# A change to a kernel

A Trainium2 kernel in raw Bass. Each change is traced through the code before it is run; then its result is given, and at the end why.

## The inputs

From the reference program:

~~~python
kernel_name = 'mk_metaformer_d1_conv_nchw256_r2_0886f8'
~~~

The reference program's inputs, by name, type and shape:

~~~text
x: float32 [16, 128, 32, 32]
L0_conv_w_qkv: float32 [768, 128]
L0_conv_w_out: float32 [128, 256]
L0_conv_b_out: float32 [128]
L0_ffn_Wr: float32 [128, 8]
L0_ffn_br: float32 [8]
L0_ffn_W1: float32 [8, 128, 128]
L0_ffn_b1: float32 [8, 128]
L0_ffn_g1: float32 [8, 128]
L0_ffn_be1: float32 [8, 128]
L0_ffn_m1: float32 [8, 128]
L0_ffn_v1: float32 [8, 128]
L0_ffn_W2: float32 [8, 128, 128]
L0_ffn_b2: float32 [8, 128]
L0_ffn_g2: float32 [8, 128]
L0_ffn_be2: float32 [8, 128]
L0_ffn_m2: float32 [8, 128]
L0_ffn_v2: float32 [8, 128]
L0_ffn_Wo: float32 [8, 128, 128]
L0_ffn_bo: float32 [8, 128]
~~~

## The kernel

This version passes the check below. Parts that the changes do not touch are left out, as marked.

~~~python
from contextlib import ExitStack
import numpy as np
import concourse.bass as bass
from concourse import mybir
F32 = mybir.dt.float32
F32R = mybir.dt.float32r
ALU = mybir.AluOpType
ACT = mybir.ActivationFunctionType
AX = mybir.AxisListType
IMAGES, C, SIDE = 16, 128, 32
PIXELS = SIDE * SIDE
CHUNKS = PIXELS // 128
HEADS, HEAD_DIM = 8, 32
LATENT = HEADS * HEAD_DIM
EXPERTS, HIDDEN = 8, 128
BANK = 512
LN_C_EPS, LN_T_EPS, BN_EPS = 1e-6, 1e-5, 1e-3
G1, V1, B1, M1, BE1, G2, V2, B2, M2, BE2 = range(10)
S1, T1, S2 = range(3)
MINUS_HALF, BN_EPS_K, ONE_C, MINUS_ONE = range(4)
CONSTANTS = {MINUS_HALF: -0.5, BN_EPS_K: BN_EPS, ONE_C: 1.0 / C, MINUS_ONE: -1.0}
TWO_MEAN, DIFFERENCE, SQUARES, BETWEEN, MINUS_MEAN, WITHIN, VARIANCE = range(7)
SHIFT, RSTD = range(2)
# ... lines 24 to 27 left out
def at(t, n):
    return isinstance(t, int) and t == n
def metaformer_kernel(nc, x, w_qkv, w_out, b_out, Wr, br, W1, W2, Wo, small, bo, ident_in, heads_in, out):
# ... lines 31 to 42 left out
    with ExitStack() as ctx:
        def sb(name, shape, dt=F32):
            return ctx.enter_context(nc.sbuf_tensor(name, shape, dt))
        def sem(name):
            return ctx.enter_context(nc.semaphore(name))
        psum = ctx.enter_context(nc.psum_tensor("psum", [128, 8, BANK], F32))
# ... lines 49 to 52 left out
        ident = sb("ident", [128, 128])
# ... lines 54 to 56 left out
        bo_sb = sb("bo_sb", [EXPERTS, C])
        bo_full = sb("bo_full", [EXPERTS, C])
# ... lines 59 to 61 left out
        route_all = sb("route_all", [128, EXPERTS, PIXELS])
        def as_tokens(n):
            return route_all[:, n].rearrange("p (n c) -> p n c", n=CHUNKS)
        heads = sb("heads", [128, 128])
        wqkv_sb = sb("wqkv_sb", [128, 6, C])
        wout_sb = sb("wout_sb", [C, LATENT])
        bout_sb = sb("bout_sb", [C, 1])
        wkT_hi = sb("wkT_hi", [C, LATENT], F32R)
        wkT_lo = sb("wkT_lo", [C, LATENT], F32R)
        w_raw = sb("w_raw", [128, 3, EXPERTS, 128])
# ... lines 72 to 74 left out
        cols = sb("cols", [HIDDEN, 3, EXPERTS])
        minus_mean = sb("minus_mean", [128, 128])
        xT = sb("xT", [128, CHUNKS, C])
        x1T = sb("x1T", [128, CHUNKS, C])
        ln_wait = sb("ln_wait", [128, CHUNKS])
# ... lines 80 to 82 left out
        x_res = [sb(f"x_res{p}", [C, PIXELS]) for p in range(2)]
        sb("spacer", [128, 56])
        xn_hi = [sb(f"xn_hi{p}", [C, PIXELS], F32R) for p in range(2)]
        xn_lo = [sb(f"xn_lo{p}", [C, PIXELS], F32R) for p in range(2)]
        ek = [route_all[:, j] for j in (0, 1)]
        ekT = route_all[:, 2:4].rearrange("p e (n d) -> p (e n) d", d=LATENT)
        negmax = sb("negmax", [128, 2])
        rawmax = sb("rawmax", [128, 2, 2])
        sums = [sb(f"sums{p}", [128, 2]) for p in range(2)]
        rsum = sb("rsum", [128, 2])
        gT = sb("gT", [C, LATENT])
# ... lines 94 to 99 left out
        rows = sb("rows", [128, 2 * PIXELS])
# ... lines 101 to 103 left out
        p_tok, p_chan, p_k, p_e, p_g = banks(0, 2), banks(2, 2), banks(4, 2), banks(6, 1), banks(7, 1)
        k_out = [p_k, p_tok]
        p_late = banks(6, 2)
        e_out = [p_e, p_tok[:, 0:BANK], p_tok[:, BANK:PIXELS], p_e]
        ident_loaded, small_loaded = sem("ident_loaded"), sem("small_loaded")
# ... lines 109 to 115 stand in the diff
        res_loaded = [sem(f"res_loaded{p}") for p in range(2)]
        x1_stored = [sem(f"x1_stored{p}") for p in range(2)]
        rows_stored, rows_loaded = [sem(f"rows_stored{p}") for p in range(2)], sem("rows_loaded")
        rows_turned, rows_moved = sem("rows_turned"), sem("rows_moved")
# ... lines 120 to 126 stand in the diff
        k_done, tx_done, y_done = sem("k_done"), sem("tx_done"), sem("y_done")
        m_done, mx_done, e_done, g_done = sem("m_done"), sem("mx_done"), sem("e_done"), sem("g_done")
        x1t_done, last_turned = sem("x1t_done"), sem("last_turned")
        exp_done, m_hi_done = sem("exp_done"), sem("m_hi_done")
        e_moved, xn_hi_done = sem("e_moved"), sem("xn_hi_done")
        copy1_done, copy2_done = sem("copy1_done"), sem("copy2_done")
# ... lines 133 to 165 left out
        routeT = sb("routeT", [EXPERTS, PIXELS])
        route_rows = heads[0:EXPERTS * CHUNKS, :]
        bias_out = x1T[:].rearrange("p n c -> p (n c)")
        sb("spacer_experts", [128, 104])
        xs_in = [sb(f"xs_in{p}", [C, PIXELS]) for p in range(2)]
        xs_hi = [sb(f"xs_hi{p}", [C, PIXELS], F32R) for p in range(2)]
        xs_lo = [sb(f"xs_lo{p}", [C, PIXELS], F32R) for p in range(2)]
        h1_hi = [sb(f"h1_hi{p}", [HIDDEN, PIXELS], F32R) for p in range(2)]
        h1_lo = [sb(f"h1_lo{p}", [HIDDEN, PIXELS], F32R) for p in range(2)]
        z2_early = [sb(f"z2_early{p}", [HIDDEN, PIXELS])[:] for p in range(2)] + [
            t[:].rearrange("p n c -> p (n c)") for t in (feat, xn2T)]
        feat_most = sb("feat_most", [C, PIXELS])
        h2w = [w_raw[:, p].rearrange("p e h -> p (e h)") for p in range(3)] + [feat_most[:]]
        h2_hi = [sb(f"h2_hi{p}", [HIDDEN, PIXELS], F32R) for p in range(2)] + xn_hi
        h2_lo = [sb(f"h2_lo{p}", [HIDDEN, PIXELS], F32R) for p in range(2)] + xn_lo
        x_in = [route_all[:, 6], route_all[:, 7], z2_early[0], z2_early[1]]
        x_tokens = [xT[:], as_tokens(4), xs_in[1][:].rearrange("p (n c) -> p n c", c=C), as_tokens(5)]
        x1_tokens = [x1T[:], w_raw[:, 2]]
# ... lines 184 to 190 stand in the diff
        route_loaded = [sem(f"route_loaded{e}") for e in range(EXPERTS)]
        x1_loaded = [sem(f"x1_loaded{p}") for p in range(2)]
        out_stored = [sem(f"out_stored{p}") for p in range(2)]
# ... lines 194 to 200 left out
        t2_ready, wo_t2_done, bo_full_done = sem("t2_ready"), sem("wo_t2_done"), sem("bo_full_done")
# ... lines 202 to 204 left out
        def slots(engine, slot, begin=BRIDGED):
# ... lines 206 to 219 left out
        def _(sp):
            sp.dma_start(ident[:], ident_in).then_inc(ident_loaded, 16)
            sp.dma_start(x_in[0][:, 0:BANK], x[0][:, 0:BANK]).then_inc(x0_loaded, 16)
            sp.dma_start(x_in[0][:, BANK:PIXELS], x[0][:, BANK:PIXELS]).then_inc(in_loaded[0], 16)
# ... lines 224 to 230 stand in the diff
            sp.dma_start(wr_sb[:], Wr).then_inc(expert_w, 16)
            sp.dma_start(br_sb[:], br).then_inc(expert_w, 16)
            for k, w in enumerate((W1, W2, Wo)):
                sp.dma_start(w_raw[:, k], w.rearrange("e c h -> c e h")).then_inc(expert_w, 16)
            for u in (2, 3):
                sp.dma_start(x_in[u], x[u]).then_inc(in_loaded[u], 16)
            def load_rows(b):
                wait(sp, xs_made, b)
                sp.dma_start(rows[:].rearrange("p (k c) -> p k c", k=2),
                             rows_dram[b + 4].rearrange("o (k c) -> o k c", k=3)[:, 0:3:2, :].to_broadcast([128, 2, PIXELS])
# ... lines 241 to 244 left out
            def step(t, r, s, n, a, c, f, d):
                p = r % 2
                q = 1 - p
                store_rows(t, p)
                if a:
                    sp.wait_ge(rows_stored[p], stored_count(t, p))
                    wait(sp, x_scaled, t)
                    if at(t, 0):
                        sp.wait_ge(by_head_done, 2)
                    if not isinstance(t, int):
                        sp.wait_ge(w_split, 2)
                    sp.dma_start(rstd_rows(t), rows_dram[t, 0:1, PIXELS:2 * PIXELS].to_broadcast([128, PIXELS])).then_inc(r_loaded, 16)
                if not isinstance(t, int) or t >= 2:
                    sp.wait_ge(x1_stored[p], 8 * t - 8 * p)
                if not isinstance(t, int) or t + 4 < IMAGES:
                    sp.wait_ge(xn_lo_done, t + 1)
                    wait(sp, y_moved, t)
                    sp.dma_start(x_in[r], x[t + 4]).then_inc(in_loaded[r], 16)
                if at(t, IMAGES - 4):
                    sp.wait_ge(rows_stored[0], stored_count(4, 0))
                    sp.wait_ge(x1_stored[0], 16)
                    sp.wait_ge(by_head_done, 2)
                    load_rows(0)
                    sp.dma_start(xs_in[0][:], x1_dram[0]).then_inc(xs_loaded[0], 16)
                if at(t, IMAGES - 1):
                    sp.wait_ge(rows_stored[1], stored_count(5, 1))
                    sp.wait_ge(x1_stored[1], 16)
                    sp.wait_ge(g_done, IMAGES - 1)
                    sp.dma_start(xs_in[1][:], x1_dram[1]).then_inc(xs_loaded[1], 16)
# ... lines 274 to 291 left out
            for e in (4, 3, 5, 6, 7):
                sp.dma_start(route_all[:, e, :], route_dram[e:e + 1, :].to_broadcast([128, PIXELS])).then_inc(route_loaded[e], 16)
# ... lines 294 to 298 left out
            def load(b, p):
                sp.wait_ge(xs_lo_done, b - 1)
                sp.wait_ge(xs_hi_done, b - 1)
                sp.dma_start(xs_in[p][:], x1_dram[b]).then_inc(xs_loaded[p], 16)
# ... lines 303 to 313 left out
            for n, px in enumerate(LAST_PIECES):
# ... lines 315 to 319 left out
        def _(pe):
            def step(t, r, s, n, a, c, f, d):
                p = r % 2
                q = 1 - p
# ... lines 324 to 336 stand in the diff
                    pe.wait_ge(w1_shifted, 1)
                    pe.wait_ge(cols_done, 1)
                    spread_scales(p_chan, S2)
# ... lines 340 to 342 left out
                if f:
                    pe.wait_ge(x1_done, t - 1)
                    turn(p_chan, lambda n: x_res[p][:, 128 * n:128 * (n + 1)]).then_inc(x1t_done, 1)
# ... lines 346 to 351 left out
                if c:
                    pe.wait_ge(y_moved, t)
                    for j in range(2):
                        mm = pe.matmul(p_g[:, 256:384], wqkv_sb[:, j, :], y_sb[:, j, :], start=j == 0, stop=j == 1)
                    mm.then_inc(m_done, 1)
# ... lines 357 to 360 left out
                if c:
                    pe.wait_ge(m_lo_done, t)
                    wait(pe, copy2_done, t - 1)
# ... lines 364 to 378 stand in the diff
                pe.wait_ge(exp_done, exponentials)
# ... lines 380 to 389 stand in the diff
                        mm = pe.matmul(p_g[32 * h:32 * (h + 1), 128 * j:128 * (j + 1)],
                                       gT[:, 128 * j + 32 * h:128 * j + 32 * (h + 1)],
                                       by_head[:, j, 128 * h:128 * (h + 1)], start=True, stop=True)
                mm.then_inc(y_done, 1)
            def add_m(q):
                for n in range(2):
                    px = slice(BANK * n, BANK * (n + 1))
                    pe.matmul(p_chan[:, px], mT_hi[:], xn_hi[q][:, px], start=True, stop=False)
                    pe.matmul(p_chan[:, px], mT_hi[:], xn_lo[q][:, px], start=False, stop=False)
                    mm = pe.matmul(p_chan[:, px], mT_lo[:], xn_hi[q][:, px], start=False, stop=True)
                mm.then_inc(mx_done, 1)
            def turn_rows(t, k, bank):
                pe.wait_ge(ln_done, t + 3)
                wait(pe, rows_moved, t + 1)
                if bank is p_e and not at(t, -1):
                    pe.wait_ge(e_moved, 4 * t + 4)
                pe.transpose(bank[0:3 * CHUNKS, 384:512],
                             norms[:, k].rearrange("p f k n -> p (f k n)")[:, CHUNKS:4 * CHUNKS], ident[:]).then_inc(rows_turned, 1)
            def keep_running(count):
                for _ in range(count):
                    pe.matmul(p_late[:, 0:128], minus_mean[:], minus_mean[:], start=True, stop=True)
            def spread_scales(dst, col):
                for e in range(EXPERTS):
                    mm = pe.transpose(dst[:, 128 * e:128 * (e + 1)], cols[:, col, e:e + 1].to_broadcast([128, 128]), ident[:])
# ... lines 414 to 423 stand in the diff
                pe.wait_ge(by_head_moved, 2)
                for e in range(EXPERTS):
                    mm = pe.matmul(p_g[0:EXPERTS, 256:384], t2_diag[:].rearrange("p e f -> p (e f)")[:, 8 * e:8 * (e + 1)],
                                   w_raw[:, 2, e, :], start=e == 0, stop=e == EXPERTS - 1)
                mm.then_inc(wo_t2_done, 1)
            def turn(dst, chunk):
                return turn_part(dst, 128, chunk)
            def turn_part(dst, rows, chunk, first=0, last=CHUNKS):
                for n in range(first, last):
                    mm = pe.transpose(dst[0:rows, 128 * n:128 * (n + 1)], chunk(n), ident[:])
                return mm
            def k_half(t, p, j):
                half = slice(128 * j, 128 * (j + 1))
                if j == 0:
                    if at(t, 0):
                        pe.wait_ge(xn0_lo_done, 1)
                        pe.wait_ge(copy1_done, 1)
                        pe.wait_ge(wk_moved, 1)
                    else:
                        pe.wait_ge(xn_lo_done, t + 1)
                        pe.wait_ge(copy1_done, min(t + 3, IMAGES) if isinstance(t, int) else t + 3)
                for n in range(2):
                    px = slice(BANK * n, BANK * (n + 1))
                    if at(t, 0) and (j, n) == (0, 1):
                        pe.wait_ge(xn_lo_done, 1)
                    for w, xs in ((wkT_hi, xn_hi), (wkT_lo, xn_hi), (wkT_hi, xn_lo)):
                        mm = pe.matmul(k_out[j][:, px], w[:, half], xs[p][:, px],
                                       start=w is wkT_hi and xs is xn_hi, stop=xs is xn_lo)
                    mm.then_inc(k_done, 1)
            def turn_e(t, i):
# ... lines 454 to 458 left out
                for n in range(2):
                    chunk = 2 * i + n
                    for j in range(2):
                        mm = pe.transpose(e_out[i][:, 256 * n + 128 * j:256 * n + 128 * (j + 1)],
                                          ek[j][:, 128 * chunk:128 * (chunk + 1)], ident[:])
                mm.then_inc(e_done, 1)
            def add_g(t, r, i):
                pe.wait_ge(e_moved, 4 * t + i + 1)
                if at(t, 0) and i == 0:
                    pe.wait_ge(bo_full_done, 1)
                for n in range(2):
                    chunk = 2 * i + n
                    mm = pe.matmul(p_g[:, 0:LATENT], x_tokens[r][:, chunk, :], ekT[:, chunk, :],
                                   start=chunk == 0, stop=chunk == CHUNKS - 1)
                if i == 3:
                    mm.then_inc(g_done, 1)
            def layer(dst, which, e, hi, lo, first, last):
                for w, part in ((w_hi, hi), (w_lo, hi), (w_hi, lo)):
                    for n in range(2):
                        px = slice(BANK * n, BANK * (n + 1))
                        mm = pe.matmul(dst[:, px], w[:, which, e, :], part[:, px],
                                       start=first and w is w_hi and part is hi, stop=last and part is lo, skip_group_check=True)
                return mm
            def half_layer1(dst, s, n):
                px = slice(BANK * n, BANK * (n + 1))
                for w, part in ((w_hi, xs_hi[0]), (w_lo, xs_hi[0]), (w_hi, xs_lo[0])):
                    mm = pe.matmul(dst[:, px], w[:, 0, s, :], part[:, px], start=w is w_hi and part is xs_hi[0],
                                   stop=part is xs_lo[0], skip_group_check=True)
                return mm
            def half_layer2(n):
                px = slice(BANK * n, BANK * (n + 1))
                for w, part in ((w_hi, h1_hi[0]), (w_lo, h1_hi[0]), (w_hi, h1_lo[0])):
                    mm = pe.matmul(z2[:, px], w[:, 1, 0, :], part[:, px], start=w is w_hi and part is h1_hi[0],
                                   stop=part is h1_lo[0], skip_group_check=True)
                return mm
# ... lines 494 to 511 left out
            def layer3(s, k, image):
# ... lines 513 to 519 left out
                if isinstance(s, int) and s == SLOTS - 1 + L3_LAG:
                    for n in range(2):
                        px = slice(BANK * n, BANK * (n + 1))
                        pe.wait_ge(last_low_done, n + 1)
                        for w, part in ((w_hi, h2_hi), (w_lo, h2_hi), (w_hi, h2_lo)):
                            mm = pe.matmul(y[:, px], w[:, 2, e, :], part[r][:, px], start=False, stop=part is h2_lo,
                                           skip_group_check=True)
                        mm.then_inc(l3_done, 1)
# ... lines 528 to 530 left out
            keep_running(6)
            pe.wait_ge(ident_loaded, 16)
            pe.wait_ge(x0_loaded, 16)
            turn_part(p_k, 128, lambda n: x_in[0][:, 128 * n:128 * (n + 1)], 0, 4).then_inc(x0_turned, 1)
# ... lines 535 to 545 stand in the diff
            mm.then_inc(wkT_done, 1)
            pe.wait_ge(ln_done, 1)
# ... lines 548 to 555 stand in the diff
            pe.wait_ge(g_moved, IMAGES)
            heads_out()
            pe.wait_ge(x1_done, IMAGES - 1)
            half_layer1(p_k, 1, 0)
            half_layer1(p_k, 1, 1).then_inc(l1_done, 1)
            pe.wait_ge(y_moved, IMAGES)
            turn_rows(IMAGES, 0, p_g)
            for j in range(2):
                mm = pe.matmul(p_g[:, 256:384], wqkv_sb[:, j, :], y_sb[:, j, :], start=j == 0, stop=j == 1)
            mm.then_inc(m_done, 1)
# ... lines 566 to 571 left out
            turn(p_late, lambda n: x_res[1][:, 128 * n:128 * (n + 1)]).then_inc(x1t_done, 1)
            layer2(1, 1)
            pe.wait_ge(copy2_done, IMAGES)
            turn_rows(IMAGES + 1, 1, p_g)
# ... lines 576 to 578 left out
            turn(p_chan, lambda n: feat[:, n, :]).then_inc(turned, 1)
            pe.wait_ge(rows_moved, IMAGES + 3)
            layer1_into(p_late, 3)
# ... lines 582 to 586 left out
            turn(p_chan, lambda n: xn2T[:, n, :]).then_inc(last_turned, 1)
# ... lines 588 to 591 left out
            for n in range(CHUNKS):
                mm = pe.matmul(p_late[:, EXPERTS * n:EXPERTS * (n + 1)], featT[:, 128 * n:128 * (n + 1)], wr_sb[:], start=True, stop=True)
            mm.then_inc(logits_done, 1)
            turn_rows(IMAGES + 2, 2, p_g)
            layer2(3, 3)
            pe.wait_ge(route_done, 1)
            pe.transpose(p_chan[0:EXPERTS * CHUNKS, 0:128], route[:].rearrange("p e n -> p (e n)"), ident[:]).then_inc(routeT_done, 1)
            pe.wait_ge(rows_moved, IMAGES + 4)
            turn(p_late, lambda n: route[:, 0, n:n + 1].to_broadcast([128, 128])).then_inc(spread, 1)
            pe.wait_ge(h1_lo_done, 5)
            turn(p_k, lambda n: route[:, 1, n:n + 1].to_broadcast([128, 128])).then_inc(spread, 1)
            pe.wait_ge(z2_moved, EARLY)
            turn(p_tok, lambda n: route[:, 2, n:n + 1].to_broadcast([128, 128])).then_inc(spread, 1)
# ... lines 605 to 607 left out
            for n in range(2):
                mm = pe.matmul(y[:, BANK * n:BANK * (n + 1)], bo_full[:], routeT[:, BANK * n:BANK * (n + 1)], start=True, stop=True)
            mm.then_inc(bias_done, 1)
            pe.wait_ge(spread_moved[0], 1)
            layer1_into(p_late, 5)
# ... lines 613 to 627 left out
        def _(act):
            def expert_weights_high(k):
                nc.scalar.copy(w_hi[:, k].rearrange("p e h -> p (e h)"),
                               w_raw[:, k].rearrange("p e h -> p (e h)")).then_inc(w_hi_done, 1)
            def step(t, r, s, n, a, c, f, d):
                p = r % 2
                q = 1 - p
                if c:
                    act.wait_ge(g_done, t)
                    wait(act, y_done, t - 1)
                    nc.scalar.copy(gT[:], p_g[:, 0:LATENT]).then_inc(g_moved, 1)
                    move_rows(t, p, p_e)
                exp_half(t, p, 0)
                if at(t, 0):
# ... lines 642 to 648 stand in the diff
                    wait(act, norm2_last, t - 3)
                    if at(t, 3):
                        act.wait_ge(w_split, 1)
                    nc.scalar.copy(x1_tokens[p], p_chan.rearrange("p (n c) -> p n c", c=C)).then_inc(copy2_done, 1)
                if c:
                    act.wait_ge(m_done, t)
                    wait(act, mx_done, t - 1)
                    nc.scalar.copy(mT_hi[:], p_g[:, 256:384]).then_inc(m_hi_done, 1)
                move_e(t, r, 0)
                move_e(t, r, 1)
                if s and not at(t, 0):
                    copy_x(t + 3, (r + 3) % 4)
# ... lines 661 to 669 left out
                if at(t, 0):
                    high_part(t, (r + 1) % 4, q)
                    copy_x(3, 3)
                    act.wait_ge(expert_w, 6 * 16)
# ... lines 674 to 682 left out
            def copy_x(u, k, src=p_k):
                act.wait_ge(tx_done, u + 1)
                nc.scalar.copy(x_tokens[k], src.rearrange("p (n c) -> p n c", c=C)).then_inc(copy1_done, 1)
            def high_part(t, k, q):
                act.wait_ge(x_scaled, t + 1)
                wait(act, mx_done, t)
                nc.scalar.copy(xn_hi[q][:], x_in[k]).then_inc(xn_hi_done, 1)
            def norm2_high(image, q):
                act.wait_ge(ln_done, image + 6)
                act.wait_ge(feat_done, image)
                k = (image + 3) % 4
                for n in range(norm2_split(image)):
                    ins = nc.scalar.activation(xn2T[:, n, :], x1_tokens[q][:, n, :], ACT.Identity,
                                               bias=norms[:, k, SHIFT, 1, n:n + 1], scale=norms[:, k, RSTD, 1, n:n + 1])
                ins.then_inc(norm2_first, 1)
# ... lines 698 to 709 stand in the diff
                    act.wait_ge(rows_stored[q], stored_count(index, q) - 16)
                nc.scalar.activation(rows_out[q][:], bank[0:3 * CHUNKS, 384:512], ACT.Identity,
                                     bias=row_bias[:, 0:1]).then_inc(rows_moved, 1)
            def first_xs_high(b):
                act.wait_ge(xs_made, b + 1)
                nc.scalar.copy(xs_hi[b][:], xs_in[b][:]).then_inc(xs_hi_done, 1)
            def move_e(t, r, i):
# ... lines 717 to 720 left out
                for n in range(2):
                    chunk = 2 * i + n
                    ins = nc.scalar.activation(ekT[:, chunk, :], e_out[i][:, LATENT * n:LATENT * (n + 1)], ACT.Identity,
                                               scale=norms[:, (r + 2) % 4, RSTD, 0, chunk:chunk + 1])
                ins.then_inc(e_moved, 1)
# ... lines 726 to 738 left out
            def z2_out(s):
                act.wait_ge(l2_done, s + 1)
                nc.scalar.copy(z2_early[s], z2).then_inc(z2_moved, 1)
            def keep_spread(e, src):
# ... lines 743 to 745 left out
                nc.scalar.copy(route_all[:, e, :], src).then_inc(spread_moved[e], 1)
            def h2_high(s, k):
                r = k % RING
                act.wait_ge(h2w_done, s + 2 if at(s, EARLY - 1) else s + 1)
                wait(act, l3_done, s - RING + 1)
                nc.scalar.copy(h2_hi[r][:], h2w[r]).then_inc(h2_hi_done, 1)
            act.wait_ge(x0_turned, 1)
# ... lines 753 to 768 stand in the diff
            nc.scalar.copy(gT[:], p_g[:, 0:LATENT]).then_inc(g_moved, 1)
            move_rows(IMAGES, 0, p_e)
            act.wait_ge(x1t_done, IMAGES - 1)
            act.wait_ge(norm2_first, IMAGES - 3 - SHARED)
            act.wait_ge(norm2_last, IMAGES - 3)
            nc.scalar.copy(x1T[:], p_tok).then_inc(copy2_done, 1)
            act.wait_ge(m_done, IMAGES)
            move_rows(IMAGES + 1, 1, p_g)
            act.wait_ge(mx_done, IMAGES - 1)
            nc.scalar.copy(mT_hi[:], p_g[:, 256:384]).then_inc(m_hi_done, 1)
# ... lines 779 to 781 left out
            nc.scalar.copy(xT[:], p_late).then_inc(copy2_done, 1)
            z2_out(1)
            move_rows(IMAGES + 2, 0, p_g)
            h1_high(2, 2)
            act.wait_ge(turned, 1)
            nc.scalar.mul(feat_most[:], p_chan, 1.0 / IMAGES).then_inc(feat_most_moved, 1)
            act.wait_ge(ln_done, IMAGES + 5)
            act.wait_ge(feat_done, IMAGES - 1)
            for n in range(norm2_split(IMAGES - 1), MIDDLE):
                ins = nc.scalar.activation(xn2T[:, n, :], xT[:, n, :], ACT.Identity,
                                           bias=norms[:, 2, SHIFT, 1, n:n + 1], scale=norms[:, 2, RSTD, 1, n:n + 1])
            ins.then_inc(norm2_middle, 1)
# ... lines 794 to 799 left out
            move_rows(IMAGES + 3, 1, p_g)
            act.wait_ge(routeT_done, 1)
            nc.scalar.copy(route_rows, p_chan[0:EXPERTS * CHUNKS, 0:128]).then_inc(routeT_moved, 1)
            z2_out(3)
            keep_spread(2, p_tok)
            h2_high(0, 0)
            keep_spread(0, p_late)
# ... lines 807 to 809 left out
            nc.scalar.copy(bias_out, y).then_inc(bias_moved, 1)
# ... lines 811 to 814 left out
            def slot(s, k, image):
# ... lines 816 to 819 left out
                if k % EXPERTS == 4 and exists(s + EXPERTS):
# ... lines 821 to 823 left out
                    nc.scalar.copy(xs_hi[p][:], xs_in[p][:]).then_inc(xs_hi_done, 1)
            slots(act, slot)
        @block.vector
        def _(dve):
            flat = [w_raw[:, k].rearrange("p e h -> p (e h)") for k in range(3)]
            def step(t, r, s, n, a, c, f, d):
# ... lines 830 to 833 left out
                if c:
# ... lines 835 to 837 left out
                    dve.wait_ge(y_done, t)
                    wait(dve, m_done, t - 1)
                    for j in range(2):
# ... lines 841 to 846 stand in the diff
                if at(t, 1):
                    scale_weights(1)
# ... lines 849 to 856 stand in the diff
                if c:
                    dve.wait_ge(m_hi_done, t)
                    nc.vector.tensor_tensor(mT_lo[:], p_g[:, 256:384], mT_hi[:].bitcast(F32), ALU.subtract).then_inc(m_lo_done, 1)
# ... lines 860 to 863 left out
                if c:
                    dve.wait_ge(mx_done, t)
                    dve.wait_ge(res_loaded[q], 8 * t + (0 if q else 8))
                    nc.vector.scalar_tensor_tensor(out=x_res[q][:], in0=p_chan, scalar=bout_sb[:, 0:1], in1=x_res[q][:],
                                                   op0=ALU.add, op1=ALU.add).then_inc(x1_done, 1)
                if a:
                    dve.wait_ge(xn_hi_done, t + 2)
                    nc.vector.tensor_tensor(xn_lo[q][:], x_in[(r + 1) % 4], xn_hi[q][:].bitcast(F32), ALU.subtract).then_inc(xn_lo_done, 1)
# ... lines 872 to 877 left out
            def scale_first(half):
                px = slice(BANK * half, BANK * (half + 1))
                dve.wait_ge(r0_spread, half + 1)
                nc.vector.tensor_tensor(x_in[0][:, px], x_in[0][:, px], p_tok[:, px], ALU.mult).then_inc(x0_scaled, 1)
            def centre(k, n, order):
                nc.vector.tensor_reduce(w_mean[:, k:k + n], wqkv_sb[:, k:k + n, :], AX.X, ALU.add).then_inc(mean_done, 1)
                dve.wait_ge(mean_done, 2 * order + 1)
                nc.vector.tensor_scalar(w_mean[:, k:k + n], w_mean[:, k:k + n], 1.0 / C, None, ALU.mult).then_inc(mean_done, 1)
                dve.wait_ge(mean_done, 2 * order + 2)
                return nc.vector.tensor_tensor(wqkv_sb[:, k:k + n, :], wqkv_sb[:, k:k + n, :],
                                               w_mean[:, k:k + n].unsqueeze(2).to_broadcast([128, n, C]), ALU.subtract)
            def scale_weights(k):
                dve.wait_ge(expert_w, 6 * 16)
                dve.wait_ge(bcast_done, k + 1)
                nc.vector.tensor_tensor(flat[k], flat[k], p_chan, ALU.mult).then_inc(scaled, 1)
            def halves(k, tokens, image):
                halves_part(k, tokens, image, 0, CHUNKS).then_inc(stats_done[k], 1)
            def halves_part(k, tokens, image, first, last):
                dve.wait_ge((copy1_done, copy2_done)[k], image + 1)
                for n in range(first, last):
                    ins = nc.vector.bn_stats(st[:, k, n, :], tokens[:, n, :])
                return ins
            def norm2_part(image, tokens):
# ... lines 901 to 903 left out
                for n in range(norm2_split(image)):
                    ins = nc.vector.tensor_scalar(xn2T[:, n, :], tokens[:, n, :], norms[:, k, RSTD, 1, n:n + 1],
                                                  norms[:, k, SHIFT, 1, n:n + 1], ALU.mult, ALU.add)
                ins.then_inc(norm2_first, 1)
            def statistics(t, ks):
# ... lines 909 to 916 left out
                nc.vector.tensor_tensor(o[:, SQUARES], h[:, :, :, 2], h[:, :, :, 5], ALU.add).then_inc(sums_done, 1)
# ... lines 918 to 921 left out
                nc.vector.scalar_tensor_tensor(out=o[:, WITHIN], in0=o[:, SQUARES], scalar=1.0 / C, in1=eps[:, ks],
                                               op0=ALU.mult, op1=ALU.add).then_inc(terms_done, 1)
                dve.wait_ge(terms_done, t + 3)
                nc.vector.tensor_tensor(o[:, VARIANCE], o[:, WITHIN], o[:, BETWEEN], ALU.add).then_inc(var_done, 1)
            def head_max(t, j):
                for n in range(2):
                    dve.wait_ge(k_done, 4 * t + 2 * j + n + 1)
                    nc.vector.tensor_reduce(rawmax[:, j, n:n + 1], k_out[j][:, BANK * n:BANK * (n + 1)], AX.X, ALU.max).then_inc(max_done, 1)
# ... lines 930 to 938 left out
            def weigh(s, k):
# ... lines 940 to 948 left out
                if at(s, 0) or at(s, 1):
                    dve.wait_ge(spread, s + 1)
                    weights = (p_late, p_k)[s]
# ... lines 952 to 957 left out
            def finish(b, p):
                dve.wait_ge(l3_done, EXPERTS * (b + 1))
                dve.wait_ge(x1_biased, b + 1)
                nc.vector.tensor_tensor(x_res[p][:], y, x_res[p][:], ALU.add).then_inc(out_done, 1)
# ... lines 962 to 964 left out
                nc.vector.bn_stats(st[:, 0, n, :], x_tokens[0][:, n, :])
            dve.wait_ge(copy1_done, 1)
            for n in range(4, CHUNKS):
# ... lines 968 to 978 stand in the diff
            nc.vector.tensor_tensor(xn_lo[0][:, 0:BANK], x_in[0][:, 0:BANK], xn_hi[0][:, 0:BANK].bitcast(F32),
                                    ALU.subtract).then_inc(xn0_lo_done, 1)
            dve.wait_ge(xn_hi_done, 1)
            nc.vector.tensor_tensor(xn_lo[0][:, BANK:PIXELS], x_in[0][:, BANK:PIXELS], xn_hi[0][:, BANK:PIXELS].bitcast(F32),
# ... lines 983 to 991 left out
            for j in range(2):
                ins = nc.vector.tensor_scalar(y_sb[:, j, :], p_g[:, 128 * j:128 * (j + 1)], rsum[:, j:j + 1], None, ALU.mult)
            ins.then_inc(y_moved, 1)
            halves_part(1, x1T, IMAGES - 2, 0, CHUNKS).then_inc(stats_done[1], 1)
            dve.wait_ge(m_hi_done, IMAGES)
            nc.vector.tensor_tensor(mT_lo[:], p_g[:, 256:384], mT_hi[:].bitcast(F32), ALU.subtract).then_inc(m_lo_done, 1)
# ... lines 998 to 1000 left out
            nc.vector.scalar_tensor_tensor(out=x_res[1][:], in0=p_chan, scalar=bout_sb[:, 0:1], in1=x_res[1][:],
                                           op0=ALU.add, op1=ALU.add).then_inc(x1_done, 1)
# ... lines 1003 to 1011 left out
            nc.vector.scalar_tensor_tensor(out=featT, in0=p_chan, scalar=1.0 / IMAGES, in1=feat_most[:],
                                           op0=ALU.mult, op1=ALU.add).then_inc(feat_moved, 1)
            dve.wait_ge(logits_done, 1)
            nc.vector.tensor_tensor(logits[:], p_late[:, 0:CHUNKS * EXPERTS].rearrange("p (n e) -> p n e", e=EXPERTS),
                                    br_sb[:].unsqueeze(1).to_broadcast([128, CHUNKS, EXPERTS]), ALU.add).then_inc(step_done, 1)
# ... lines 1017 to 1019 left out
            nc.vector.tensor_tensor(shifted[:], logits[:], top[:].unsqueeze(2).to_broadcast([128, CHUNKS, EXPERTS]),
                                    ALU.subtract).then_inc(step_done, 1)
            dve.wait_ge(grown_done, 1)
            nc.vector.tensor_reduce(total[:], grown[:], AX.X, ALU.add).then_inc(step_done, 1)
# ... lines 1024 to 1026 left out
            nc.vector.tensor_tensor(route[:].rearrange("p e n -> p n e"), grown[:], share[:].unsqueeze(2).to_broadcast([128, CHUNKS, EXPERTS]),
# ... lines 1028 to 1045 left out
            for n in range(2):
                px = slice(BANK * n, BANK * (n + 1))
# ... lines 1048 to 1050 left out
            for n, px in enumerate(LAST_PIECES):
                dve.wait_ge(l3_done, SLOTS + (n > 0))
                nc.vector.tensor_tensor(x_res[1][:, px], y[:, px], x_res[1][:, px], ALU.add).then_inc(last_done, 1)
        @block.gpsimd
        def _(pool):
            nc.gpsimd.memset(minus_mean[:], -1.0 / 128).then_inc(const_set, 1)
# ... lines 1057 to 1067 left out
            def bn(ins):
                steps[0] += 1
                ins.then_inc(bn_step, 1)
                pool.wait_ge(bn_step, steps[0])
            pool.wait_ge(small_loaded, 16)
            def scales(k, g, v, s):
                bn(nc.gpsimd.tensor_tensor(bn_std[:, k], small_sb[:, v], const[:, BN_EPS_K, 0:EXPERTS], ALU.add))
                bn(nc.gpsimd.tensor_tensor(bn_tmp[:, k], bn_std[:, k], const[:, MINUS_HALF, 0:EXPERTS], ALU.pow))
# ... lines 1076 to 1081 stand in the diff
                nc.gpsimd.tensor_tensor(cols[:, T1], bn_std[:, 0], const[:, ONE_C, 0:EXPERTS], ALU.mult).then_inc(first_cols_done, 1)
            def second_layer():
                scales(1, G2, V2, S2)
                bn(nc.gpsimd.tensor_tensor(bn_std[:, 1], small_sb[:, B2], small_sb[:, M2], ALU.subtract))
                bn(nc.gpsimd.tensor_tensor(bn_tmp[:, 1], bn_std[:, 1], cols[:, S2], ALU.mult))
                nc.gpsimd.tensor_tensor(t2[:], bn_tmp[:, 1], small_sb[:, BE2], ALU.add).then_inc(cols_done, 1)
# ... lines 1088 to 1091 left out
            def statistics(t, k, ks):
# ... lines 1093 to 1095 left out
                ins = nc.gpsimd.tensor_tensor(norms[:, k, RSTD, ks], terms[:, VARIANCE, ks],
                                              const[:, MINUS_HALF].rearrange("p (k n) -> p k n", k=2)[:, ks], ALU.pow)
                if ks.stop == 1:
                    ins.then_inc(ln_done, 1)
                else:
                    ins.then_inc(rstd_done, 1)
# ... lines 1102 to 1104 left out
            def norm2(image, k, src, chunks):
                pool.wait_ge(ln_done, image + 6)
                wait(pool, feat_done, image)
                nc.gpsimd.tensor_tensor(ln_wait[:], const[:, ONE_C, 0:CHUNKS], const[:, ONE_C, 0:CHUNKS], ALU.add)
                for n in chunks:
                    ins = nc.gpsimd.tensor_scalar(xn2T[:, n, :], src[:, n, :], norms[:, k, RSTD, 1, n:n + 1],
                                                  norms[:, k, SHIFT, 1, n:n + 1], ALU.mult, ALU.add)
                ins.then_inc(norm2_last, 1)
            def scale_x(t, k):
                pool.wait_ge(r_loaded, 16 * t + 16)
                pool.wait_ge(tx_done, t + 2)
                nc.gpsimd.tensor_tensor(x_in[k], x_in[k], rstd_rows(t), ALU.mult).then_inc(x_scaled, 1)
            def scale_xs(b, p):
                pool.wait_ge(xs_loaded[p], 8 * b + (8 if p else 16))
                pool.wait_ge(rows_loaded, 16 * b + 16)
                nc.gpsimd.tensor_tensor(xs_in[p][:], xs_in[p][:], rows[:, PIXELS:], ALU.mult).then_inc(xs_scaled, 1)
            def shift_xs(b, p):
                pool.wait_ge(xs_scaled, b + 1)
                nc.gpsimd.tensor_tensor(xs_in[p][:], xs_in[p][:], rows[:, 0:PIXELS], ALU.add).then_inc(xs_made, 1)
            def low_part(k, count):
                pool.wait_ge(w_hi_done, count)
                nc.gpsimd.tensor_tensor(w_lo[:, k].rearrange("p e h -> p (e h)"), w_raw[:, k].rearrange("p e h -> p (e h)"),
                                        w_hi[:, k].rearrange("p e h -> p (e h)").bitcast(F32), ALU.subtract).then_inc(w_split, 1)
            def split_low(b, p):
                pool.wait_ge(xs_hi_done, b + 1)
                nc.gpsimd.tensor_tensor(xs_lo[p][:], xs_in[p][:], xs_hi[p][:].bitcast(F32), ALU.subtract).then_inc(xs_lo_done, 1)
# ... lines 1131 to 1160 left out
            def add_feature(image):
# ... lines 1162 to 1165 left out
                nc.gpsimd.tensor_tensor(feat[:], feat[:], xn2T[:], ALU.add).then_inc(feat_done, 1)
# ... lines 1167 to 1170 left out
            def bias_x1(b, p):
                pool.wait_ge(x1_loaded[p], 8 * b + (8 if p else 16))
                nc.gpsimd.tensor_tensor(x_res[p][:], x_res[p][:], bias_out, ALU.add).then_inc(x1_biased, 1)
# ... lines 1174 to 1232 left out
~~~

## The check

Each version is built for the chip and then run in the instruction-level simulator with its race detector on. The run must end, and the outputs must be finite and agree with the reference within bounds. A version can fail by a data race, a semaphore race, a deadlock, NaN or inf, wrong values, a read of memory that it has not written, or a refusal by the build. The simulator fills memory that was never written with NaN and refuses most reads of bytes that still belong to an earlier tile. The race detector takes semaphore waits and drains, with what follows from them, as order. Queue order serves between TensorE's matmuls and transposes, except in the row-tile case below; on another engine it does not order a compute instruction's write after an earlier compute instruction's read, whatever the distance. It also counts as data races, when nothing orders them, two engines on one PSUM bank and 32-partition quadrant, reads included; two matmuls from different row tiles of one tiling mode into one bank and quadrant; and two Pool instructions in which different Q7 cores both read or both write the same 16 partitions, the cores being counted from each operand's start partition. A wait on an engine's compute instruction covers its earlier compute instructions. Most reads of SBUF or PSUM bytes last written under another tensor's name are refused, padding included.

## Change 1, to the kernel above

~~~diff
--- before.py
+++ after.py
@@ -109,7 +109,7 @@
         x0_loaded, x0_turned, x0_copied = sem("x0_loaded"), sem("x0_turned"), sem("x0_copied")
         x0_scaled, xn0_hi_done, xn0_lo_done = sem("x0_scaled"), sem("xn0_hi_done"), sem("xn0_lo_done")
         r0_spread, r_loaded, x_scaled = sem("r0_spread"), sem("r_loaded"), sem("x_scaled")
-        first_cols_done = sem("first_cols_done")
+        first_cols_done, scale1_done = sem("first_cols_done"), sem("scale1_done")
         attn_w = sem("attn_w")
         expert_w = sem("expert_w")
         in_loaded = [sem(f"in_loaded{r}") for r in range(4)]
@@ -120,7 +120,7 @@
         xs_scaled, xs_made = sem("xs_scaled"), sem("xs_made")
         const_set = sem("const_set")
         wT_done, wkT_done, wk_hi_done, wk_moved = sem("wT_done"), sem("wkT_done"), sem("wk_hi_done"), sem("wk_moved")
-        mean_done, wk_centred, w_centred, wout_spread = sem("mean_done"), sem("wk_centred"), sem("w_centred"), sem("wout_spread")
+        mean_done, wk_centred, w_centred, wout_turned = sem("mean_done"), sem("wk_centred"), sem("w_centred"), sem("wout_turned")
         by_head_done, by_head_moved = sem("by_head_done"), sem("by_head_moved")
         bn_step, cols_done, bcast_done, scaled = sem("bn_step"), sem("cols_done"), sem("bcast_done"), sem("scaled")
         shift_done, w1_shifted, w_hi_done, w_split = sem("shift_done"), sem("w1_shifted"), sem("w_hi_done"), sem("w_split")
@@ -184,7 +184,7 @@
         def rstd_rows(t):
             return xs_in[0][:] if isinstance(t, int) and t < 4 else w_raw[:, 0].rearrange("p e h -> p (e h)")
         by_head = feat_most[:].rearrange("p (j n) -> p j n", j=2)
-        wout_by_head = xs_in[0][:].rearrange("p (j h c) -> p j h c", j=2, h=4)
+        woutT = xs_in[0][:, 0:LATENT]
         z1, z2, y = [banks(4, 2), banks(6, 2)], banks(0, 2), banks(2, 2)
         xs_loaded = [sem(f"xs_loaded{p}") for p in range(2)]
         route_stored = sem("route_stored")
@@ -224,7 +224,6 @@
             sp.dma_start(small_sb[:], small).then_inc(small_loaded, 16)
             sp.dma_start(wqkv_sb[:], w_qkv.rearrange("(t p) c -> p t c", p=128)).then_inc(attn_w, 16)
             sp.dma_start(wout_sb[:], w_out).then_inc(attn_w, 16)
-            sp.dma_start(heads[:], heads_in).then_inc(attn_w, 16)
             sp.dma_start(bout_sb[:], b_out).then_inc(attn_w, 16)
             sp.dma_start(x_in[1], x[1]).then_inc(in_loaded[1], 16)
             sp.dma_start(bo_sb[:], bo).then_inc(expert_w, 16)
@@ -324,13 +323,8 @@
                 k_half(t, p, 0)
                 k_half(t, p, 1)
                 if at(t, 0):
-                    pe.wait_ge(copy1_done, 2)
-                    product_by_head(0)
-                    product_by_head(1)
-                    pe.wait_ge(wk_moved, 1)
-                    pe.wait_ge(first_cols_done, 1)
-                    spread_scales(p_chan, S1)
-                    pe.wait_ge(by_head_moved, 1)
+                    pe.wait_ge(expert_w, 6 * 16)
+                    shifts_through_wo()
                     turn_rows(-1, 3, p_e)
                     turn_x(2, 2, 1)
                 if at(t, 1):
@@ -364,15 +358,14 @@
                     add_m(q)
                 turn_e(t, 2)
                 if at(t, 0):
-                    pe.wait_ge(expert_w, 6 * 16)
-                    shifts_through_wo()
+                    shift_weights()
                 add_g(t, r, 0)
                 turn_e(t, 3)
+                add_g(t, r, 1)
+                add_g(t, r, 2)
                 if at(t, 0):
-                    shift_weights()
                     turn_x(3, 3, 1)
-                for i in range(1, 4):
-                    add_g(t, r, i)
+                add_g(t, r, 3)
                 turn_rows(t, r, p_e)
             def turn_x(u, k, exponentials):
                 pe.wait_ge(in_loaded[k], in_count(u, k))
@@ -380,10 +373,11 @@
                 pe.wait_ge(copy1_done, u)
                 turn(p_k, lambda n: x_in[k][:, 128 * n:128 * (n + 1)]).then_inc(tx_done, 1)
             def product_by_head(j):
-                pe.wait_ge(w_centred, 1)
-                pe.wait_ge(wout_spread, j + 1)
-                pe.matmul((p_e, p_g)[j], wqkv_sb[:, 4 + j, :], wout_by_head[:, j].rearrange("p h c -> p (h c)"),
-                          start=True, stop=True).then_inc(by_head_done, 1)
+                for h in range(4):
+                    rows_of_head = slice(HEAD_DIM * h, HEAD_DIM * (h + 1))
+                    mm = pe.matmul((p_e, p_g)[j][:, 128 * h:128 * (h + 1)], wqkv_sb[rows_of_head, 4 + j, :],
+                                   woutT[rows_of_head, 128 * j:128 * (j + 1)], start=True, stop=True)
+                mm.then_inc(by_head_done, 1)
             def heads_out():
                 for j in range(2):
                     for h in range(4):
@@ -414,10 +408,11 @@
                 mm.then_inc(bcast_done, 1)
             def shift_weights():
                 pe.wait_ge(scaled, 1)
+                pe.wait_ge(first_cols_done, 1)
                 for e in range(EXPERTS):
-                    pe.matmul(p_chan[:, 128 * e:128 * (e + 1)], minus_mean[:], w_raw[:, 0, e, :], start=True, stop=False)
-                    mm = pe.matmul(p_chan[:, 128 * e:128 * (e + 1)], cols[:, T1, e:e + 1].to_broadcast([128, 128]), ident[:],
-                                   start=False, stop=True)
+                    pe.transpose(p_chan[:, 128 * e:128 * (e + 1)], cols[:, T1, e:e + 1].to_broadcast([128, 128]), ident[:])
+                    mm = pe.matmul(p_chan[:, 128 * e:128 * (e + 1)], minus_mean[:], w_raw[:, 0, e, :], start=False, stop=True,
+                                   skip_group_check=True)
                 mm.then_inc(shift_done, 1)
             def shifts_through_wo():
                 pe.wait_ge(t2_ready, 1)
@@ -535,11 +530,13 @@
             pe.wait_ge(in_loaded[0], 16)
             turn_part(p_k, 128, lambda n: x_in[0][:, 128 * n:128 * (n + 1)], 4, CHUNKS).then_inc(tx_done, 1)
             keep_running(5)
-            pe.wait_ge(attn_w, 4 * 16)
+            pe.wait_ge(attn_w, 3 * 16)
             for j in range(2):
                 mm = pe.transpose(p_chan[:, BANK + 128 * j:BANK + 128 * (j + 1)],
                                   wout_sb[:, 128 * j:128 * (j + 1)], ident[:])
             mm.then_inc(wT_done, 1)
+            pe.wait_ge(in_loaded[1], 16)
+            turn(p_late, lambda n: x_in[1][:, 128 * n:128 * (n + 1)]).then_inc(tx_done, 1)
             pe.wait_ge(wk_centred, 1)
             for k in range(2):
                 mm = pe.transpose(p_chan[:, 128 * k:128 * (k + 1)], wqkv_sb[:, 2 + k, :], ident[:])
@@ -548,8 +545,14 @@
             for first in (0, 4):
                 turn_part(p_tok, 128, lambda n: norms[:, 2, RSTD, 0, n:n + 1].to_broadcast([128, 128]),
                           first, first + 4).then_inc(r0_spread, 1)
-            pe.wait_ge(in_loaded[1], 16)
-            turn(p_late, lambda n: x_in[1][:, 128 * n:128 * (n + 1)]).then_inc(tx_done, 1)
+            pe.wait_ge(wk_moved, 1)
+            pe.wait_ge(wout_turned, 1)
+            pe.wait_ge(scale1_done, 1)
+            spread_scales(p_chan, S1)
+            pe.wait_ge(copy1_done, 2)
+            pe.wait_ge(w_centred, 1)
+            product_by_head(0)
+            product_by_head(1)
             rounds(pe, step)
             pe.wait_ge(h1_lo_done, 1)
             turn(p_tok, lambda n: x_res[0][:, 128 * n:128 * (n + 1)]).then_inc(x1t_done, 1)
@@ -642,7 +645,6 @@
                     move_rows(0, 0, p_e)
                 exp_half(t, p, 1)
                 if at(t, 0):
-                    move_by_head(1)
                     copy_x(2, 2)
                 if f:
                     act.wait_ge(x1t_done, t - 1)
@@ -698,12 +700,6 @@
             def move_by_head(j):
                 act.wait_ge(by_head_done, j + 1)
                 nc.scalar.copy(by_head[:, j], (p_e, p_g)[j]).then_inc(by_head_moved, 1)
-            def spread_wout(j):
-                act.wait_ge(wT_done, 1)
-                for h in range(4):
-                    ins = nc.scalar.activation(wout_by_head[:, j, h], p_chan[:, BANK + 128 * j:BANK + 128 * (j + 1)], ACT.Identity,
-                                               scale=heads[:, HEAD_DIM * h:HEAD_DIM * h + 1])
-                ins.then_inc(wout_spread, 1)
             def move_rows(index, q, bank):
                 act.wait_ge(rows_turned, index + 1)
                 if not isinstance(index, int) or index >= 2:
@@ -753,16 +749,17 @@
             nc.scalar.copy(x_tokens[0][:, 0:4, :], p_k[:, 0:BANK].rearrange("p (n c) -> p n c", c=C)).then_inc(x0_copied, 1)
             act.wait_ge(tx_done, 1)
             nc.scalar.copy(x_tokens[0][:, 4:CHUNKS, :], p_k[:, BANK:PIXELS].rearrange("p (n c) -> p n c", c=C)).then_inc(copy1_done, 1)
-            spread_wout(0)
+            act.wait_ge(wT_done, 1)
+            nc.scalar.copy(woutT, p_chan[:, BANK:BANK + LATENT]).then_inc(wout_turned, 1)
             act.wait_ge(wkT_done, 1)
             nc.scalar.copy(wkT_hi[:], p_chan[:, 0:LATENT]).then_inc(wk_hi_done, 1)
+            copy_x(1, 1, p_late)
             act.wait_ge(x0_scaled, 1)
             nc.scalar.copy(xn_hi[0][:, 0:BANK], x_in[0][:, 0:BANK]).then_inc(xn0_hi_done, 1)
             act.wait_ge(x0_scaled, 2)
             nc.scalar.copy(xn_hi[0][:, BANK:PIXELS], x_in[0][:, BANK:PIXELS]).then_inc(xn_hi_done, 1)
-            copy_x(1, 1, p_late)
-            spread_wout(1)
             move_by_head(0)
+            move_by_head(1)
             rounds(act, step)
             act.wait_ge(g_done, IMAGES)
             act.wait_ge(y_done, IMAGES - 1)
@@ -841,6 +838,8 @@
                         ins = nc.vector.tensor_scalar(y_sb[:, j, :], p_g[:, 128 * j:128 * (j + 1)], rsum[:, j:j + 1], None, ALU.mult)
                     ins.then_inc(y_moved, 1)
                 if at(t, 0):
+                    dve.wait_ge(wo_t2_done, 1)
+                    nc.vector.tensor_tensor(bo_full[:], p_g[0:EXPERTS, 256:384], bo_sb[:], ALU.add).then_inc(bo_full_done, 1)
                     centre(0, 2, 2)
                     scale_weights(0)
                     halves(0, x_tokens[2], 2)
@@ -849,8 +848,6 @@
                 if n:
                     statistics(t, slice(0, 2 if d else 1))
                 if at(t, 0):
-                    dve.wait_ge(wo_t2_done, 1)
-                    nc.vector.tensor_tensor(bo_full[:], p_g[0:EXPERTS, 256:384], bo_sb[:], ALU.add).then_inc(bo_full_done, 1)
                     dve.wait_ge(shift_done, 1)
                     dve.wait_ge(scaled, 1)
                     nc.vector.tensor_tensor(flat[0], flat[0], p_chan, ALU.add).then_inc(w1_shifted, 1)
@@ -968,11 +965,11 @@
                 ins = nc.vector.bn_stats(st[:, 0, n, :], x_tokens[0][:, n, :])
             ins.then_inc(stats_done[0], 1)
             statistics(-2, OF_X)
-            dve.wait_ge(attn_w, 4 * 16)
+            dve.wait_ge(attn_w, 3 * 16)
             centre(2, 2, 0).then_inc(wk_centred, 1)
+            centre(4, 2, 1).then_inc(w_centred, 1)
             dve.wait_ge(wk_hi_done, 1)
             nc.vector.tensor_tensor(wkT_lo[:], p_chan[:, 0:LATENT], wkT_hi[:].bitcast(F32), ALU.subtract).then_inc(wk_moved, 1)
-            centre(4, 2, 1).then_inc(w_centred, 1)
             scale_first(0)
             scale_first(1)
             dve.wait_ge(xn0_hi_done, 1)
@@ -1076,6 +1073,7 @@
                 bn(nc.gpsimd.tensor_tensor(cols[:, s], bn_tmp[:, k], small_sb[:, g], ALU.mult))
             def first_layer():
                 scales(0, G1, V1, S1)
+                nc.gpsimd.tensor_copy(ln_wait[:], cols[:, S1]).then_inc(scale1_done, 1)
                 bn(nc.gpsimd.tensor_tensor(bn_std[:, 0], small_sb[:, B1], small_sb[:, M1], ALU.subtract))
                 bn(nc.gpsimd.tensor_tensor(bn_tmp[:, 0], bn_std[:, 0], cols[:, S1], ALU.mult))
                 bn(nc.gpsimd.tensor_tensor(bn_std[:, 0], bn_tmp[:, 0], small_sb[:, BE1], ALU.add))
~~~

### Trace

1. The diff, hunk by hunk.
 - Semaphores: `scale1_done` is added; `wout_spread` becomes `wout_turned`.
 - `wout_by_head` over all of `xs_in[0]` becomes `woutT = xs_in[0][:, 0:LATENT]`.
 - SP: the load of `heads` goes, so `attn_w` totals 48.
 - PE step 0: the products and the S1 spread leave; `shifts_through_wo()` moves up; `shift_weights()` and `turn_x(3, 3, 1)` move among the `add_g` calls.
 - `product_by_head`: four 32-row matmuls per `j` into `p_e` (bank 6) or `p_g` (bank 7).
 - `shift_weights`: transpose of T1, then `minus_mean` matmul with `start=False` into `p_chan`.
 - PE prologue: image 1 is turned early into `p_late`; S1 spread and products follow the r0 spread.
 - ACT: `spread_wout` becomes one copy; `copy_x(1, 1, p_late)` and `move_by_head(1)` move up.
 - DVE: `bo_full` moves before `centre(0, 2, 2)`; `centre(4, 2, 1)` moves before `wkT_lo`.
 - Pool: `tensor_copy(ln_wait[:], cols[:, S1])` increments `scale1_done`.

2. `attn_w` and `heads`. The increments left are `wqkv_sb`, `wout_sb`, `bout_sb`: 3*16 = 48, and both waits ask for `3 * 16`. The printed reader of the loaded `heads` was `spread_wout`, which is gone. `route_rows` is written by ACT after `routeT_done`, under the same tensor. The count agrees.

3. `woutT`. Who writes it before the product reads it? PE transposes `wout_sb` into `p_chan[:, 512:768]`, bank 3, increments `wT_done`; ACT waits for 1 and copies 256 columns to `xs_in[0]`, incrementing `wout_turned`. PE waits `wout_turned` 1 before the S1 spread and the products. The later overwrite of `xs_in[0]` by `rstd_rows(0)` waits `by_head_done, 2`, and each product call increments it once, after its fourth matmul. Queue completion on TensorE is in order, so the value 2 covers all eight reads.

4. Values of the product. For j=0, h=1 the contraction runs over partitions 32..63: `wqkv_sb[32:64, 4, :]` by `woutT[32:64, 0:128]`, output `p_e[:, 128:256]`. The old form contracted 128 rows with the other heads' rows masked to zero through `heads`. The same sums result, so the arithmetic stands.

5. Where in the array do these four matmuls run? Both operands start at partitions 0, 32, 64 and 96 for h = 0..3, with K = 32 and M = 128. The Trainium skill's TensorE page says the row tile follows from the start partition of `lhsT` and `rhs`, and that matmuls in distinct row groups run concurrently. So h=0 is in row tile 0 and h=1 in row tile 32, both in the 32-row mode.

6. Which bank do they write? For j=0, `(p_e, p_g)[j][:, 128 * h:128 * (h + 1)]` gives columns 0..127, 128..255, 256..383, 384..511 of bank 6, over all 128 partitions, thus all four quadrants. For j=1 it is the same in bank 7. Does anything stand between h=0 and h=1? The loop holds only `mm = pe.matmul(...)`; there is no wait, and the sole increment is after the loop. Disjoint columns do not help: the skill's PSUM page says that different row tiles may not access one bank at the same time, that the hardware does not arbitrate, and that such writes from one tiling mode into one bank and quadrant raise a collision. The check counts exactly that pair, and queue order is not accepted across row tiles. Both h=0/h=1 and every later pair meet it.

7. Is there a contrast in the existing code that excuses it? `heads_out` takes `gT[:, ...]` over 128 partitions, K = 128, and puts outputs at `32 * h` partitions: column tiles with disjoint quadrants. That pattern is different from the new one.

8. Prologue hazards around it. `turn(p_late...)` makes `tx_done` 2; `copy_x(1, 1, p_late)` waits 2 and raises `copy1_done` to 2; the products wait for 2 before overwriting banks 6 and 7. `keep_running(5)` wrote bank 6 earlier on PE with full rows. The S1 spread into banks 2 and 3 waits `wk_moved` (DVE's last read of bank 2, and ACT's read before it through `wk_hi_done`) and `wout_turned` (ACT's read of bank 3). These close.

9. `w_centred` now precedes `wk_moved` on DVE. `centre` order 0 uses `mean_done` 1 and 2, order 1 uses 3 and 4, order 2 uses 5 and 6; the issue order remains 0, 1, 2. No cycle appears: `wk_hi_done` needs `wkT_done`, which needs `wk_centred` only.

10. Pool. `cols[:, S1]` is [128, 8] and `ln_wait` is [128, CHUNKS] = [128, 8]. The write of `cols[:, S1]` is waited on through `bn`. Both operands start at partition 0. PE waits `scale1_done` 1, and the copy follows the waited write. Later `bn` waits also cover the copy.

11. `shift_weights`. For e=0 the fp32 transpose writes columns 0..127 and sets their bits, as the skill's PSUM page measured for fp32 transposes; the following matmul adds. For e=1 the transpose may clear bank 2's bits, but e=0 is already summed. For e=7 the same holds in bank 3. The wait for `scaled` 1 covers DVE's read of `p_chan`, and `first_cols_done` covers T1.

12. `bo_full`. `shifts_through_wo` waits `by_head_moved, 2`, so ACT has left bank 7. DVE reads after `wo_t2_done`, and `add_g(0, ...)` waits `bo_full_done`. PE reaches the Wo sums before that wait, so no printed cycle forms. Lines 830 to 833 and the definition part at 709 are left out.

13. Weighing. The semaphores, aliases and values traced here hold. The four matmuls of `product_by_head(0)` write one bank and all its quadrants from four row tiles with nothing between them, on every schedule and before the main rounds begin. The forecast is a data race reported as a PSUM bank conflict there.

Verdict before the run: it fails with a data race (chance of passing: 5 in 100).

### Result

The version failed with a data race.

~~~text
PsumBankConflict: PSUM bank conflict (core 0): PE WRITE(psum) and the earlier PE WRITE(psum) both use PSUM bank 6, partitions 0-31, and nothing orders them: the earlier instruction is PE instruction #48 and engine PE is only synchronized with PE instructions through #31. PSUM collision: two Tensor Engine matmuls from different row tiles (stationary operands at SBUF partitions 0 and 32, tiling mode 32x128) write the same PSUM bank quadrant (partitions 0-127 and 0-127) without ordering. The PE array runs different row tiles of one tiling mode concurrently; on trn2 this is NRT error 1004 (PSUM_COLLISION) at 4 or more fp32 columns per matmul and silently wrong sums at 1-2 columns.
Prior Instruction I-499 :  PE Matmult wait:S[w_centred]>=1 out=[dt.float32@psum_set+3072:[[4096, 128], [1, 128]]] in=[dt.float32@xs_in0_set:[[1024, 32], [1, 128]], dt.float32@wqkv_sb_set+512:[[768, 32], [1, 128]]] start_tensor_calc=True stop_tensor_calc=True tile_size=(32, 128) tile_position=(0, 0) 
Current Instruction I-500 :  PE Matmult out=[dt.float32@psum_set+3200:[[4096, 128], [1, 128]]] in=[dt.float32@xs_in0_set+32768:[[1024, 32], [1, 128]], dt.float32@wqkv_sb_set+25088:[[768, 32], [1, 128]]] start_tensor_calc=True stop_tensor_calc=True tile_size=(32, 128) tile_position=(32, 0) 
~~~

## Trying a fix

Steps 5 and 6 of the trace found this. The message's bank 6 is `p_e`. Offsets 3072 and 3200 are columns 0 and 128 of the products for h=0 and h=1, from SBUF partitions 0 and 32. Each next head must wait for the previous matmul's completion.

~~~diff
--- before.py
+++ after.py
@@ -111,4 +111,5 @@
         r0_spread, r_loaded, x_scaled = sem("r0_spread"), sem("r_loaded"), sem("x_scaled")
         first_cols_done, scale1_done = sem("first_cols_done"), sem("scale1_done")
+        head_step = sem("head_step")
         attn_w = sem("attn_w")
         expert_w = sem("expert_w")
@@ -375,7 +376,11 @@
             def product_by_head(j):
                 for h in range(4):
+                    if h:
+                        pe.wait_ge(head_step, 3 * j + h)
                     rows_of_head = slice(HEAD_DIM * h, HEAD_DIM * (h + 1))
                     mm = pe.matmul((p_e, p_g)[j][:, 128 * h:128 * (h + 1)], wqkv_sb[rows_of_head, 4 + j, :],
                                    woutT[rows_of_head, 128 * j:128 * (j + 1)], start=True, stop=True)
+                    if h < 3:
+                        mm.then_inc(head_step, 1)
                 mm.then_inc(by_head_done, 1)
             def heads_out():
~~~

The waits ask for 1, 2, 3 in bank 6 and 4, 5, 6 in bank 7, each right after the matmul that supplies the count, so all row tiles in one bank are ordered. `by_head_done` still ends at 2. One more semaphore should fit. The main risk is a fault hidden so far: `shifts_through_wo()` now waits for `t2_ready` before `turn_rows(-1, 3, p_e)`, and the Pool order behind it is left out. Chance of passing: 80 in 100.

The patched version passed the check.

The run confirms that the three `head_step` waits per `j` order the row tiles, in bank 6 and in bank 7 alike; the patched version was not run on a chip. The patch cures the fault and gives up the overlap of the four heads' matmuls within a bank. The try's "must wait" is too strong: a bank of its own for each row tile would also do. The feared fault behind `t2_ready` did not appear.

## Why change 1 failed

The deciding rule is in the message and on the Trainium skill's PSUM page: different row tiles of one tiling mode may not write one bank and quadrant unordered, and queue order does not serve there. In the kernel before the change, one matmul per `j` contracted all 128 rows against the masked `wout_by_head`, so there was only one row tile.

On a chip. The same page measured error 1004 at 4 or more fp32 columns per matmul, and these have 128.

The trace in hindsight. The forecast was right. Step 6 decided it, resting on the row tiles found in step 5.

Step 12 is false where it says "the definition part at 709 are left out": the listing says that lines 698 to 709 stand in the diff, and that hunk prints `move_by_head` and the head of `move_rows`. Lines 830 to 833 are indeed left out, so its "no printed cycle" rests partly on unseen lines.

Step 1 is false where it puts `shift_weights()` "among the `add_g` calls": in the new code it stands before `add_g(t, r, 0)`, the first of them. Step 9 is false where it says that `wkT_done` "needs `wk_centred` only": PE also passes its waits for loads before it, among them `attn_w` and the newly placed `in_loaded[1]`. None of those loads waits for `wk_moved`, so no cycle follows.

The failing run stopped in `product_by_head(0)`. PE had by then passed its wait for `scale1_done`, which the Pool copy of step 10 supplies, but the run settled nothing about steps 11 and 12. The patched version keeps the changed `shift_weights`, `bo_full` and Pool `tensor_copy` lines, and the check raised nothing there. The same conflict in bank 7 for `product_by_head(1)` was not run without the waits.

To carry over. When a full 128-row matmul is split into 32-row slices starting at different partitions, check that no two row tiles share a PSUM bank and quadrant unless they are ordered by a wait or an explicit drain; disjoint columns and TensorE queue order do not suffice.
